# A change to a kernel

A Trainium2 kernel in raw Bass. Each change is traced through the code before it is run; then its result is given, and at the end why.

## The inputs

From the reference program:

~~~python
kernel_name = 'mk_recurrent_d2_jaxref_r8_5fe01c'
~~~

The reference program's inputs, by name, type and shape:

~~~text
L0_attn_x: float32 [32, 256, 128]
L0_attn_time_decay: float32 [128, 1]
L0_attn_time_first: float32 [128, 1]
L0_attn_time_mix: float32 [1, 1, 128]
L0_attn_Wk: float32 [128, 128]
L0_attn_Wv: float32 [128, 128]
L0_attn_Wr: float32 [128, 128]
L0_attn_Wo: float32 [128, 128]
L0_ffn_k0: bool [256, 512]
L0_ffn_k1: bool [512, 512]
L0_ffn_k2: bool [512, 128]
L0_ffn_s0: float32 []
L0_ffn_s1: float32 []
L0_ffn_s2: float32 []
L1_attn_W_in: float32 [128, 512]
L1_attn_conv_w: float32 [256, 1, 4]
L1_attn_conv_b: float32 [256]
L1_attn_W_x: float32 [256, 288]
L1_attn_W_dt: float32 [16, 256]
L1_attn_b_dt: float32 [256]
L1_attn_W_out: float32 [256, 128]
L1_ffn_shared_up: float32 [2, 64, 128]
L1_ffn_shared_down: float32 [2, 128, 64]
L1_ffn_routed_up: float32 [16, 64, 128]
L1_ffn_routed_down: float32 [16, 128, 64]
L1_ffn_router_w: float32 [16, 128]
~~~

## The kernel

This version passes the check below. Parts that the changes do not touch are left out, as marked.

~~~python
from contextlib import ExitStack
import math
import concourse.bass as bass
from concourse import mybir
ALU = mybir.AluOpType
ACT = mybir.ActivationFunctionType
AX = mybir.AxisListType
F32 = mybir.dt.float32
F16 = mybir.dt.float16
BF16 = mybir.dt.bfloat16
U8 = mybir.dt.uint8
P = 128
EPS = 1e-5
ARENA = 25 * 1024
WK_EPS = 1e-9
K_CAP = 60.0
SP_CAP = 30.0
XS = 2.0 ** 11
W0S = 2.0 ** -4
W1S = 2.0 ** -9
FS = 4.0 * 2.0 ** 2
ZS = 2.0 ** -21
SEM_NAMES = """
x_loaded wq_loaded wr_loaded k0_loaded mix_loaded scal_loaded wa_loaded wk_loaded wb_loaded ident_ready const_ready rank_clear signs_ready chan_ready chain mix_ready w1_ready signs_used k0_joined const_done
square_turned square_ready absmax_ready absmax_turned absmax_diag absmax_spread absmax_all scales_ready prep_turned prep_high prep_out prep_sbuf
bn_done
a_stat a_vareps a_rstd a_centred a_xn a_xnT a_prev a_xh a_xm a_xl a_k a_v a_r a_ek a_ekm a_kv a_scanK a_scanV
# ... lines 28 to 33 left out
def build(nc, A, out):
    B, T, C = A["L0_attn_x"].shape
    SEQ = 512 // T
    N = SEQ * T
    J = N // P
    G = B * T // N
    F = A["L0_ffn_k0"].shape[1]
    FC = F // P
    POOLED = 2
    DI = A["L1_attn_W_in"].shape[1] // 2
    IC = DI // P
    DS = A["L1_attn_W_dt"].shape[0]
    TAPS = A["L1_attn_conv_w"].shape[2]
    NR, E, _ = A["L1_ffn_routed_up"].shape
    NS = A["L1_ffn_shared_up"].shape[0]
    TOP_K = 4
    UC = (NS + NR) * E // P
    RC = NR * E // P
    assert G % 2 == 0
    GP = 3
    GV = RC - GP
    I_IN, I_UP, I_RW, I_WX, I_DT, I_CW, I_CB = range(7)
    NSC = 7
    XC_S, C_FAC, B_FAC, D_FAC = range(4)
    x_d = A["L0_attn_x"].rearrange("b t c -> (b t) c").rearrange("(g p j) c -> g p (j c)", p=P, j=J)
    out_d = out.rearrange("b t c -> (b t) c").rearrange("(g p j) c -> g p (j c)", p=P, j=J)
    with ExitStack() as ctx:
        def sb(name, shape, dt=F32):
            return ctx.enter_context(nc.sbuf_tensor(name, shape, dt))
        sem = {n: ctx.enter_context(nc.semaphore(n)) for n in SEM_NAMES}
        bank = [ctx.enter_context(nc.psum_tensor(f"bank{i}", [P, 512], F32)) for i in range(8)]
        x_all = sb("x_all", [P, G * N])
        ident = sb("ident", [P, P])
        ones = sb("ones", [P, P])
        neghalf = sb("neghalf", [P, J])
        epsc = sb("epsc", [P, J])
        wsq = sb("wsq", [P, 4, P])
        k0_u = sb("k0_u", [P, 2, F], U8)
        k1_u = sb("k1_u", [P, FC, F], U8)
        k2_u = sb("k2_u", [P, FC, P], U8)
        scal = sb("scal", [P, 3])
        chan = sb("chan", [P, 3])
        w_in = sb("w_in", [P, 2 * DI])
        cw = sb("cw", [P, IC, TAPS])
        cb = sb("cb", [P, IC])
        bdt = sb("bdt", [P, IC])
        wx = sb("wx", [P, IC, 2 * DS + DI])
        wdt = sb("wdt", [P, DI])
        w_out = sb("w_out", [P, IC, P])
        up_n = sb("up_n", [P, UC, P])
        dn_n = sb("dn_n", [P, UC, P])
        rw_n = sb("rw_n", [NR, P])
        wsqT = sb("wsqT", [P, 4, P])
        w0 = sb("w0", [P, F], F16)
        w0d = sb("w0d", [P, F])
        w1 = sb("w1", [P, FC, F], F16)
        w2 = sb("w2", [P, FC, P], F16)
        sg_ = sb("sg_", [P, 2])
        sab = sb("sab", [P, 2])
        w0c = sb("w0c", [P, 1])
        w1c = sb("w1c", [P, 2])
        c3 = sb("c3", [P, 4])
        tch = sb("tch", [P, 4])
        dec = sb("dec", [P, T])
        upH = sb("upH", [P, UC * P], F16)
        upL = sb("upL", [P, UC * P], F16)
        rwH = sb("rwH", [P, NR], F16)
        rwL = sb("rwL", [P, NR], F16)
        w_inH = sb("w_inH", [P, 2 * DI], F16)
        w_inL = sb("w_inL", [P, 2 * DI], F16)
        amax = sb("amax", [P, NSC])
        amx = sb("amx", [P, 1])
        adiag = sb("adiag", [P, NSC])
        pow2 = sb("pow2", [P, NSC])
        wsc = sb("wsc", [P, NSC])
        inv = sb("inv", [P, NSC])
        xinv = sb("xinv", [P, 3])
        bnd = sb("bnd", [P, 2])
        fac = sb("fac", [P, 4])
        cws = sb("cws", [P, IC, TAPS])
        dnT = sb("dnT", [P, UC * P])
        wcH = sb("wcH", [P, IC, DI], F16)
        wcL = sb("wcL", [P, IC, DI], F16)
        wbs = sb("wbs", [P, IC])
        s1 = sb("s1", [P, IC, DS + 1])
        s1W = sb("s1W", [P, IC, P], F16)
        s2W = sb("s2W", [P, DI], F16)
        s2B = sb("s2B", [P, P], F16)
        st = sb("st", [P, J, 6])
        mv = sb("mv", [P, J, 2])
        ve = sb("ve", [P, J])
        rstd = sb("rstd", [P, J])
        xn = sb("xn", [P, J, P])
        xh = sb("xh", [P, N], F16)
        xl = sb("xl", [P, N], F16)
        xh_ = sb("xh_", [P, N], F16)
        xl_ = sb("xl_", [P, N], F16)
        thf = sb("thf", [P, N])
        gp = sb("gp", [P, N])
        sg = sb("sg", [P, N])
        prev = sb("prev", [P, SEQ, T])
        Pk = sb("Pk", [P, SEQ, T + 1])
        Pv = sb("Pv", [P, SEQ, T + 1])
        pe_ = sb("pe_", [P, J, NR + TOP_K])
        arena = sb("arena", [P, ARENA])
        used = {0: 0, 1: 0}
        def tile(layer, shape, dt=F32):
            size = math.prod(shape[1:]) * (2 if dt in (F16, BF16) else 4) // 4
            flat = arena[0:shape[0], used[layer]:used[layer] + size]
            used[layer] += size
            flat = flat if dt == F32 else flat.bitcast(dt)
            names = "abcd"[:len(shape) - 1]
            if len(names) == 1:
                return flat
            return flat.rearrange(f"p ({' '.join(names)}) -> p {' '.join(names)}", **dict(zip(names, shape[1:])))
        xm = tile(0, [P, N])
        ek = tile(0, [P, N])
# ... lines 151 to 177 left out
        gate = tile(1, [P, N])
        act = tile(1, [P, UC, N])
        prod = tile(1, [P, RC, N])
        xdt = tile(1, [P, IC, N])
# ... lines 182 to 186 left out
        H = tile(1, [P, IC, N])
# ... lines 188 to 202 left out
        loads_b = [
            (w_in[:, :], A["L1_attn_W_in"]),
            (cw[:, :, :], A["L1_attn_conv_w"].rearrange("(k p) a t -> p k (a t)", p=P)),
            (cb[:, :], A["L1_attn_conv_b"].rearrange("(k p) -> p k", p=P)),
            (bdt[:, :], A["L1_attn_b_dt"].rearrange("(k p) -> p k", p=P)),
            (wx[:, :, :], A["L1_attn_W_x"].rearrange("(k p) m -> p k m", p=P)),
            *((wdt[r + 1:r + 1 + DS, :], A["L1_attn_W_dt"]) for r in range(0, P, 32)),
            (w_out[:, :, :], A["L1_attn_W_out"].rearrange("(k p) m -> p k m", p=P)),
            (up_n[:, 0, :], A["L1_ffn_shared_up"].rearrange("s e h -> (s e) h")),
            (up_n[:, 1:UC, :], A["L1_ffn_routed_up"].rearrange("r e h -> (r e) h").rearrange("(p k) h -> p k h", k=RC)),
            (dn_n[:, 0, :].rearrange("h (s e) -> h s e", e=E), A["L1_ffn_shared_down"].rearrange("s h e -> h s e")),
            (dn_n[:, 1:UC, :].rearrange("h k (r e) -> h (k r) e", e=E),
             A["L1_ffn_routed_down"].rearrange("r h e -> h r e")),
            (rw_n[:, :], A["L1_ffn_router_w"]),
        ]
        WQ_ALL, WR_ALL, WS_ALL, WA_ALL, WK_ALL, WB_ALL = (
# ... lines 219 to 225 left out
        UB, NB = len(up_b), len(up_b) + len(dn_b)
# ... lines 227 to 233 left out
        def after(eng, semaphore, value):
            if not (isinstance(value, int) and value <= 0):
                eng.wait_ge(semaphore, value)
        def has(n):
            return not isinstance(n, int) or 0 <= n < G
        def at_most(n):
            return min(n, G) if isinstance(n, int) else n
        def bodies(eng, body, between={}):
            def peeled(n):
                body(n)
                if n in between:
                    between[n]()
            for n in range(3):
                peeled(n)
            with eng.Fori(3, G - 1) as n:
                body(n)
            for n in range(G - 1, G + 2):
                peeled(n)
        def paired(eng, body):
            for n in range(3):
                body(n, n % 2)
            with eng.Fori(0, (G - 4) // 2) as i:
                body(2 * i + 3, 1)
                body(2 * i + 4, 0)
            for n in range(G - 1, G + 2):
                body(n, n % 2)
        TAP_ORDER = ((0, 0), (0, 1), (1, 0), (0, 2), (1, 1), (1, 2))
        CONV_AT = {kt: i + 1 for i, kt in enumerate(TAP_ORDER)}
        CONV_DONE = [CONV_AT[k, TAPS - 2] for k in range(IC)]
        def xs_of(n):
            return x_all[:, bass.ds(n * N, N)]
        def seqs(ap):
            return ap.rearrange("p (s t) -> p s t", s=SEQ)
        @block.sync
        def _(sp):
# ... lines 269 to 277 left out
            for dst, src in loads_b:
                sp.dma_start(dst, src, allow_slow_non_contiguous=dst.shape[1] == IC).then_inc(sem["wb_loaded"], 16)
            with sp.Fori(2, G) as n:
                sp.wait_ge(sem["x_loaded"], n * 16)
                sp.dma_start(xs_of(n), x_d[bass.ds(n, 1)].rearrange("g p f -> (g p) f")).then_inc(sem["x_loaded"], 16)
            def store(n):
                sp.wait_ge(sem["b_out"], n + 1)
                dst = out_d[n] if isinstance(n, int) else out_d[bass.ds(n, 1)].rearrange("g p f -> (g p) f")
                sp.dma_start(dst, xs_of(n)).then_inc(sem["stored"], 16)
# ... lines 287 to 292 left out
        def _(pool):
            g = nc.gpsimd
            for dst, src in loads_k:
                pool.dma_start(dst, src).then_inc(sem["wk_loaded"], 16)
            g.memset(ident[:, :], 0.0).then_inc(sem["const_ready"], 1)
            pool.wait_ge(sem["const_ready"], 1)
            g.affine_select(out=ident[:, :], in_=ident[:, :], compare_op=ALU.not_equal, fill=1.0, base=0,
                            pattern=[[-1, P]], channel_multiplier=1).then_inc(sem["ident_ready"], 1)
            g.memset(epsc[:, :], EPS).then_inc(sem["const_ready"], 1)
            g.memset(neghalf[:, :], -0.5).then_inc(sem["const_ready"], 1)
            pool.wait_ge(sem["const_ready"], 3)
            def spread_of_rows(n, ph):
                pool.wait_ge(sem[ph + "stat"], n + 1)
                g.tensor_tensor(ve[:, :], mv[:, :, 1], epsc[:, :], ALU.add).then_inc(sem[ph + "vareps"], 1)
                pool.wait_ge(sem[ph + "vareps"], n + 1)
                g.tensor_tensor(rstd[:, :], ve[:, :], neghalf[:, :], ALU.pow).then_inc(sem[ph + "rstd"], 1)
            def normalise_step(n, ph, step):
                if step == 0:
                    spread_of_rows(n, ph)
                elif step == 1:
                    after(pool, sem[ph + "xnT"], n)
                    g.tensor_tensor(xn[:, :, :], xs_of(n).rearrange("p (j c) -> p j c", j=J),
                                    mv[:, :, 0:1].to_broadcast([P, J, P]), ALU.subtract).then_inc(sem[ph + "centred"], 1)
                else:
                    pool.wait_ge(sem[ph + "rstd"], n + 1)
                    pool.wait_ge(sem[ph + "centred"], n)
                    g.tensor_tensor(xn[:, :, :], xn[:, :, :], rstd[:, :].unsqueeze(2).to_broadcast([P, J, P]),
                                    ALU.mult).then_inc(sem[ph + "xn"], 1)
            def normalise(n, ph):
                for step in range(3):
                    normalise_step(n, ph, step)
            spread_of_rows(0, "a_")
            g.memset(wdt[:, :], 0.0).then_inc(sem["rank_clear"], 1)
            g.memset(s1W[:, :, :], 0.0).then_inc(sem["rank_clear"], 1)
            g.memset(s2B[:, :], 0.0).then_inc(sem["rank_clear"], 1)
            g.memset(ones[:, :], 1.0).then_inc(sem["const_ready"], 1)
            g.memset(prev[:, :, 0:1], 0.0).then_inc(sem["const_ready"], 1)
            g.memset(Pk[:, :, 0:1], 0.0).then_inc(sem["const_ready"], 1)
            g.memset(Pv[:, :, 0:1], 0.0).then_inc(sem["const_ready"], 1)
            g.memset(amax[:, :], 0.0).then_inc(sem["const_ready"], 1)
            g.memset(pe_[:, :, NR:], -1.0).then_inc(sem["const_ready"], 1)
            pool.wait_ge(sem["wk_loaded"], WK_ALL)
            pool.wait_ge(sem["w1_ready"], 1)
            g.tensor_scalar(w1[:, :, :], k1_u[:, :, :], w1c[:, 0:1], w1c[:, 1:2], ALU.mult, ALU.add)
            g.tensor_scalar(w2[:, :, :], k2_u[:, :, :], 2.0, -1.0, ALU.mult, ALU.add).then_inc(sem["w1_ready"], 1)
            def layer0(n):
                f, m = n, n - 1
                if has(m):
                    for j in range(POOLED):
                        pool.wait_ge(sem["a_hi1"], FC * m + j + 1)
                        g.tensor_tensor(hl[:, 1, j, :], relu[:, j, :], hh[:, 1, j, :], ALU.subtract).then_inc(sem["a_low"], 1)
                    pool.wait_ge(sem["a_rec"], m + 1)
                    pool.wait_ge(sem["a_ysr"], m + 1)
                    after(pool, sem["a_s"], m)
                    g.tensor_tensor(ya[:, :], ysr[:, :], rec[:, :], ALU.mult).then_inc(sem["a_y"], 1)
                if has(f) and has(f + 1):
                    normalise(f + 1, "a_")
                if has(f):
                    pool.wait_ge(sem["a_wkc"], f + 1)
                    pool.wait_ge(sem["a_scanK"], f + 1)
                    g.tensor_tensor(seqs(wk[:, :]), seqs(wkc[:, :]), Pk[:, :, 0:T], ALU.add).then_inc(sem["a_wk"], 1)
                    pool.wait_ge(sem["a_kvc"], f + 1)
                    pool.wait_ge(sem["a_scanV"], f + 1)
                    g.tensor_tensor(seqs(wkv[:, :]), seqs(kvc[:, :]), Pv[:, :, 0:T], ALU.add).then_inc(sem["a_wkv"], 1)
                    pool.wait_ge(sem["a_wkv"], f + 1)
                    pool.wait_ge(sem["a_sr"], f + 1)
                    g.tensor_tensor(ysr[:, :], wkv[:, :], sr[:, :], ALU.mult).then_inc(sem["a_ysr"], 1)
            bodies(pool, layer0, {G - 1: lambda: spread_of_rows(0, "b_")})
            def spread_gates(n):
                wide = [P, J, NR, P // NR]
                pool.wait_ge(sem["b_gt"], n + 1)
                pool.wait_ge(sem["b_rs"], n + 1)
                after(pool, sem["b_gtT"], n)
                g.tensor_tensor(gx[:, :, :, :], gt[:, :, :].unsqueeze(3).to_broadcast(wide),
                                rs[:, :].unsqueeze(2).unsqueeze(3).to_broadcast(wide), ALU.mult).then_inc(sem["b_gx"], 1)
            def layer1(n):
                f, m = n, n - 1
                if has(m):
                    for c in range(GP):
                        pool.wait_ge(sem["b_act"], UC * m + c + 2)
                        after(pool, sem["b_down"], UC * m)
                        pool.wait_ge(sem["b_gate"], m + 1)
                        g.tensor_tensor(prod[:, c, :], act[:, c + 1, :], gate[:, :], ALU.mult).then_inc(sem["b_actp"], 1)
                if has(f) and has(f + 1):
                    spread_of_rows(f + 1, "b_")
                if has(f):
                    spread_gates(f)
            bodies(pool, layer1)
        @block.scalar
        def _(actv):
            a = nc.scalar
            actv.dma_start(*load_mix).then_inc(sem["mix_loaded"], 16)
            for dst, src in loads_s:
                actv.dma_start(dst, src).then_inc(sem["scal_loaded"], 16)
            for dst, src in loads_a:
                actv.dma_start(dst, src).then_inc(sem["wa_loaded"], 16)
            def square_out(half):
                actv.wait_ge(sem["square_turned"], half + 1)
                a.activation(wsqT[:, 2 * half:2 * half + 2, :].rearrange("p a b -> p (a b)"),
                             (b_S, b_F)[half][:, 0:2 * P], ACT.Copy).then_inc(sem["square_ready"], 1)
            square_out(0)
            actv.wait_ge(sem["scal_loaded"], WS_ALL)
            a.activation(sg_[:, :], scal[:, 0:2], ACT.Sign).then_inc(sem["signs_ready"], 1)
            actv.wait_ge(sem["mix_ready"], 1)
            def channel_factors():
                actv.wait_ge(sem["wa_loaded"], WA_ALL)
                a.activation(tch[:, 0:1], chan[:, 0:1], ACT.Exp).then_inc(sem["chan_ready"], 1)
                actv.wait_ge(sem["chan_ready"], 1)
                a.activation(tch[:, 1:2], tch[:, 0:1], ACT.Exp, scale=-1.0).then_inc(sem["chan_ready"], 1)
                a.activation(tch[:, 2:3], chan[:, 1:2], ACT.Exp).then_inc(sem["chan_ready"], 1)
                square_out(1)
            def high(layer, n, j):
                actv.wait_ge(sem[("a_z0", "a_z1")[layer]], FC * n + j + 1)
                if layer:
                    after(actv, sem["a_f"], n)
                src = b_Z[layer][j][:, :]
                if layer and j < POOLED:
                    after(actv, sem["a_low"], POOLED * n)
                    a.activation(relu[:, j, :], src, ACT.Relu).then_inc(sem["a_relu"], 1)
                    actv.wait_ge(sem["a_relu"], POOLED * n + j + 1)
                    src = relu[:, j, :]
                a.activation(hh[:, layer, j, :], src, ACT.Relu).then_inc(sem[("a_hi0", "a_hi1")[layer]], 1)
            def layer0(n):
                f, m = n, n - 1
                if has(f):
                    actv.wait_ge(sem["a_xnT"], f + 1)
                    after(actv, sem["a_xm"], f)
                    a.activation(prev[:, :, 1:T], seqs(b_T[:, :])[:, :, 0:T - 1], ACT.Copy,
                                 scale=tch[:, 3:4]).then_inc(sem["a_prev"], 1)
                    after(actv, sem["a_z0"], FC * f)
                    a.activation(xh[:, :], b_T[:, :], ACT.Copy, scale=XS).then_inc(sem["a_xh"], 1)
                    if isinstance(f, int) and f == 0:
                        channel_factors()
                if has(m):
                    high(1, m, 0)
                    high(1, m, 1)
                if has(f):
                    actv.wait_ge(sem["a_k"], f + 1)
                    after(actv, sem["a_ekm"], f)
                    a.activation(ek[:, :], b_K[:, :], ACT.Exp).then_inc(sem["a_ek"], 1)
                if has(m):
                    high(1, m, 2)
                if isinstance(f, int) and f == 0:
                    for j in range(FC):
                        high(0, 0, j)
                if has(f):
                    actv.wait_ge(sem["a_ekm"], f + 1)
                    after(actv, sem["a_wk"], f)
                    a.activation(wkc[:, :], ekm[:, :], ACT.Copy, scale=tch[:, 2:3], bias=WK_EPS).then_inc(sem["a_wkc"], 1)
                if has(m):
                    high(1, m, 3)
                if has(f):
                    actv.wait_ge(sem["a_kv"], f + 1)
                    after(actv, sem["a_wkv"], f)
                    a.activation(kvc[:, :], kv[:, :], ACT.Copy, scale=tch[:, 2:3]).then_inc(sem["a_kvc"], 1)
                    actv.wait_ge(sem["a_r"], f + 1)
                    a.activation(thr[:, :], b_RX[:, :], ACT.Tanh, scale=0.5).then_inc(sem["a_thr"], 1)
                    if not (isinstance(f, int) and f == 0):
                        high(0, f, 0)
                    actv.wait_ge(sem["a_thr"], f + 1)
                    after(actv, sem["a_ysr"], f)
                    a.activation(sr[:, :], thr[:, :], ACT.Copy, scale=0.5, bias=0.5).then_inc(sem["a_sr"], 1)
                    if not (isinstance(f, int) and f == 0):
                        high(0, f, 1)
                        high(0, f, 2)
                        high(0, f, 3)
                if has(m):
                    actv.wait_ge(sem["a_f"], m + 1)
                    after(actv, sem["a_gp"], m)
                    if isinstance(m, int) and m == 0:
                        actv.wait_ge(sem["const_done"], 2)
                    a.activation(thf[:, :], b_F[:, :], ACT.Tanh, scale=c3[:, 2:3]).then_inc(sem["a_thf"], 1)
            def weights():
                turned_high(0)
                actv.wait_ge(sem["scales_ready"], 1)
                for i in range(UB):
                    actv.wait_ge(sem["prep_turned"], i + 1)
                    w = min(UC * P - 4 * i * P, 4 * P)
                    last = a.activation(upH[:, 4 * i * P:4 * i * P + w], (b_K, b_V)[i % 2][:, 0:w], ACT.Copy,
                                        scale=wsc[:, I_UP:I_UP + 1])
                    if i == UB - 1:
                        last = a.activation(rwH[:, :], (b_K, b_V)[i % 2][:, w:w + NR], ACT.Copy, scale=wsc[:, I_RW:I_RW + 1])
                    last.then_inc(sem["prep_high"], 1)
            def turned_high(n, par=0, ps=q_T):
                actv.wait_ge(sem["b_xnT"], n + 1)
                after(actv, sem["b_up"], UC * (n - 1))
                a.activation((xh, xh_)[par][:, :], ps[:, :], ACT.Copy, scale=XS).then_inc(sem["b_xh"], 1)
            bodies(actv, layer0, {G: weights})
            GELU_SET, EXP_SET, SILU_SET = "gelu_and_others", "natural_log_exp_and_others", "silu_and_others"
            def layer1(n, par):
                f, m, t = n, n - 1, n - 2
                def gates_out():
                    actv.wait_ge(sem["b_gtT"], f + 1)
                    after(actv, sem["b_actg"], GV * f)
                    after(actv, sem["b_actp"], GP * f)
                    a.activation(gate[:, :], q_Q[:, :], ACT.Copy).then_inc(sem["b_gate"], 1)
                def ffn_silu():
                    actv.wait_ge(sem["b_down"], UC * (t + 1))
                    after(actv, sem["b_sg"], t)
                    a.activation(gp[:, :], q_F[:, :], ACT.Silu).then_inc(sem["b_g"], 1)
                def conv_input(k):
                    actv.wait_ge(sem["b_xin"], IC * f + k + 1)
                    after(actv, sem["b_conv"], IC * f * (TAPS - 1))
                    after(actv, sem["b_xc"], IC * f)
                    a.activation(u[:, k, :], q_U[k][:, :], ACT.Identity, scale=cws[:, k, TAPS - 1:TAPS],
                                 bias=cb[:, k:k + 1]).then_inc(sem["b_u0"], 1)
                def res_silu(k):
                    actv.wait_ge(sem["b_res"], IC * f + k + 1)
                    if has(t):
                        actv.wait_ge(sem["b_cr"], IC * t + k + 1)
                    a.activation(r[:, par, k, :], (q_T, q_S)[k][:, :], ACT.Silu,
                                 scale=xinv[:, I_IN:I_IN + 1]).then_inc(sem["b_r"], 1)
                def high_z():
                    actv.wait_ge(sem["b_z"], m + 1)
                    after(actv, sem["b_b"], m)
                    a.activation(z[:, :], q_D[0][:, :], ACT.Copy, scale=ZS).then_inc(sem["b_zh"], 1)
                def step_size(k):
                    actv.wait_ge(sem["b_d"], IC * m + k + 1)
                    after(actv, sem["b_delta"], IC * m)
                    a.activation(xdt[:, k, :], q_D[1 - k][:, :], ACT.Identity, scale=fac[:, D_FAC:D_FAC + 1],
                                 bias=bdt[:, k:k + 1]).then_inc(sem["b_xdt"], 1)
                def conv_silu(k):
                    actv.wait_ge(sem["b_conv"], IC * f * (TAPS - 1) + CONV_DONE[k])
                    if has(t):
                        actv.wait_ge(sem["b_bx"], IC * t + IC)
                    a.activation(xc[:, par, k, :], u[:, k, :], ACT.Silu).then_inc(sem["b_xc"], 1)
                def exponential(k):
                    actv.wait_ge(sem["b_xdt"], IC * m + k + 1)
                    a.activation(e_[:, k, :], xdt[:, k, :], ACT.Exp).then_inc(sem["b_e"], 1)
                def logarithm(k):
                    actv.wait_ge(sem["b_em"], IC * m + k + 1)
                    a.activation(e_[:, k, :], e_[:, k, :], ACT.Ln, bias=1.0).then_inc(sem["b_ln"], 1)
                def high_xc(k):
                    actv.wait_ge(sem["b_xc"], IC * f + k + 1)
                    after(actv, sem["b_c"], IC * f)
                    a.activation(xch[:, k, :], xc[:, par, k, :], ACT.Copy, scale=fac[:, XC_S:XC_S + 1]).then_inc(sem["b_xch"], 1)
                def gelu(c):
                    actv.wait_ge(sem["b_up"], UC * f + c + 1)
                    if has(m):
                        if c > GP:
                            actv.wait_ge(sem["b_actg"], GV * m + c - GP)
                        elif c:
                            actv.wait_ge(sem["b_actp"], GP * m + c)
                        else:
                            actv.wait_ge(sem["b_down"], UC * m + 1)
                    a.activation(act[:, c, :], q_U[(c + 1) % 2][:, :], ACT.Gelu, scale=xinv[:, I_UP:I_UP + 1]).then_inc(sem["b_act"], 1)
                if has(t):
                    ffn_silu()
# ... lines 541 to 559 left out
                if has(f):
                    actv.wait_ge(sem["b_lg"], f + 1)
                    after(actv, sem["b_gt"], f)
                    a.activation(pe_[:, :, 0:NR], lg[:, :, :], ACT.Exp, scale=xinv[:, I_RW:I_RW + 1]).then_inc(sem["b_pe"], 1)
                    high_xc(0)
                if has(m):
# ... lines 566 to 581 left out
        def _(dve):
            v = nc.vector
            steps = [0]
            def link(ins):
                steps[0] += 1
                ins.then_inc(sem["chain"], 1)
                dve.wait_ge(sem["chain"], steps[0])
            def row_stats(n):
                for j in range(J):
                    last = v.bn_stats(st[:, j, :], x_all[:, bass.ds(n * N + j * P, P)])
                last.then_inc(sem["bn_done"], 1)
            def row_moments(ready):
                for j in range(J):
                    last = v.bn_aggr(mv[:, j, :], st[:, j, :])
                last.then_inc(ready, 1)
# ... lines 597 to 600 left out
            def links(*instructions):
                for ins in instructions:
                    steps[0] += 1
                    ins.then_inc(sem["chain"], 1)
                dve.wait_ge(sem["chain"], steps[0])
            dve.wait_ge(sem["mix_loaded"], 16)
            v.tensor_scalar(tch[:, 3:4], chan[:, 2:3], -1.0, 1.0, ALU.mult, ALU.add).then_inc(sem["mix_ready"], 1)
            def normalised(n, ph):
                dve.wait_ge(sem[ph + "rstd"], n + 1)
                after(dve, sem[ph + "xnT"], n)
                for j in range(J):
                    last = v.tensor_scalar(xn[:, j, :], x_all[:, bass.ds(n * N + j * P, P)], mv[:, j, 0:1],
                                           rstd[:, j:j + 1], ALU.subtract, ALU.mult)
                last.then_inc(sem[ph + "xn"], 1)
# ... lines 615 to 619 left out
            v.tensor_scalar(w0c[:, :], sg_[:, 0:1], 2.0 * W0S, None, ALU.mult).then_inc(sem["signs_used"], 1)
            dve.wait_ge(sem["const_ready"], 5)
            dve.wait_ge(sem["k0_loaded"], 16)
            v.tensor_tensor(w0d[:, :], k0_u[:, 0, :], k0_u[:, 1, :], ALU.subtract).then_inc(sem["k0_joined"], 1)
            def signed_weights():
                dve.wait_ge(sem["signs_used"], 1)
                dve.wait_ge(sem["k0_joined"], 1)
                links(v.tensor_scalar(w0[:, :], w0d[:, :], w0c[:, 0:1], None, ALU.mult),
                      v.tensor_tensor(c3[:, 0:1], sab[:, 0:1], sab[:, 1:2], ALU.mult))
                v.scalar_tensor_tensor(c3[:, 1:2], c3[:, 0:1], FS, scal[:, 2:3], ALU.mult,
                                       ALU.mult).then_inc(sem["const_done"], 1)
            def decays():
                dve.wait_ge(sem["const_ready"], 7)
                dve.wait_ge(sem["chan_ready"], 3)
                dve.wait_ge(sem["const_done"], 1)
                v.tensor_scalar(c3[:, 2:3], c3[:, 1:2], 0.5, None, ALU.mult)
                v.tensor_scalar(dec[:, 0:P], ones[:, :], tch[:, 1:2], None, ALU.mult)
                v.tensor_scalar(dec[:, P:T], ones[:, 0:T - P], tch[:, 1:2], None, ALU.mult).then_inc(sem["const_done"], 1)
            def low(layer, n, j):
                dve.wait_ge(sem[("a_hi0", "a_hi1")[layer]], FC * n + j + 1)
                v.scalar_tensor_tensor(hl[:, layer, j, :], b_Z[layer][j][:, :], 0.0, hh[:, layer, j, :],
                                       ALU.max, ALU.subtract).then_inc(sem[("a_lo0", "a_lo1")[layer]], 1)
            def layer0(n):
                f, m, t = n, n - 1, n - 2
                ahead = has(f) and has(f + 1)
                if has(f):
                    dve.wait_ge(sem["a_xh"], f + 1)
                    after(dve, sem["a_r"], f)
                    v.scalar_tensor_tensor(xm[:, :], b_T[:, :], chan[:, 2:3], prev[:, :, :].rearrange("p s t -> p (s t)"),
                                           ALU.mult, ALU.add).then_inc(sem["a_xm"], 1)
                    if isinstance(f, int) and f == 0:
                        v.scalar_tensor_tensor(xl[:, :], b_T[:, :], XS, xh[:, :], ALU.mult,
                                               ALU.subtract).then_inc(sem["a_xl"], 1)
                        signed_weights()
                    if ahead:
# ... lines 655 to 657 left out
                        dve.wait_ge(sem["bn_done"], f + 2)
                    if not (isinstance(f, int) and f == 0):
                        dve.wait_ge(sem["a_z0"], FC * f)
                        v.scalar_tensor_tensor(xl[:, :], b_T[:, :], XS, xh[:, :], ALU.mult,
# ... lines 662 to 671 left out
                if has(f):
# ... lines 673 to 678 left out
                    v.tensor_tensor(kv[:, :], ekm[:, :], b_V[:, :], ALU.mult).then_inc(sem["a_kv"], 1)
                if isinstance(f, int) and f == 0:
                    for j in range(FC):
                        low(0, 0, j)
                    decays()
                    dve.wait_ge(sem["const_done"], 2)
                if has(m):
                    v.reciprocal(rec[:, N // 2:], wk[:, N // 2:]).then_inc(sem["a_rec"], 1)
                    low(1, m, 2)
                    low(1, m, 3)
                if has(f):
                    after(dve, sem["a_wk"], f)
                    for s in range(SEQ):
                        last = v.tensor_tensor_scan(Pk[:, s, 1:], dec[:, :], ekm[:, s * T:(s + 1) * T], 0.0,
                                                    ALU.mult, ALU.add)
                    last.then_inc(sem["a_scanK"], 1)
                if isinstance(f, int) and f == 1:
                    largest()
                if has(f):
                    dve.wait_ge(sem["a_kv"], f + 1)
                    after(dve, sem["a_wkv"], f)
                    for s in range(SEQ):
                        last = v.tensor_tensor_scan(Pv[:, s, 1:], dec[:, :], kv[:, s * T:(s + 1) * T], 0.0,
                                                    ALU.mult, ALU.add)
                    last.then_inc(sem["a_scanV"], 1)
                if has(f) and not (isinstance(f, int) and f == 0):
                    low(0, f, 0)
                    low(0, f, 1)
                    low(0, f, 2)
                    low(0, f, 3)
                if has(m):
                    dve.wait_ge(sem["a_thf"], m + 1)
                    after(dve, sem["a_sg"], m)
                    v.scalar_tensor_tensor(gp[:, :], thf[:, :], 1.0, b_F[:, :], ALU.add, ALU.mult).then_inc(sem["a_gp"], 1)
                    dve.wait_ge(sem["a_gp"], m + 1)
                    dve.wait_ge(sem["a_s"], m + 1)
                    after(dve, sem["a_sgT"], m)
                    v.scalar_tensor_tensor(sg[:, :], b_S[:, :], c3[:, 2:3], gp[:, :], ALU.mult, ALU.mult).then_inc(sem["a_sg"], 1)
            def magnitudes():
                flat = "p a b -> p (a b)"
                dve.wait_ge(sem["wb_loaded"], WB_ALL)
                dve.wait_ge(sem["const_ready"], 9)
                for i, w in ((I_IN, w_in[:, :]), (I_UP, up_n[:, :, :].rearrange(flat)), (I_RW, rw_n[:, :]),
                             (I_WX, wx[:, :, :].rearrange(flat)), (I_DT, wdt[:, :]),
                             (I_CW, cw[:, :, :].rearrange(flat)), (I_CB, cb[:, :])):
                    v.tensor_reduce(amax[0:w.shape[0], i:i + 1], w, AX.X, ALU.max,
                                    apply_absolute_value=True).then_inc(sem["absmax_ready"], 1)
            def largest():
                dve.wait_ge(sem["absmax_turned"], 1)
                link(v.tensor_reduce(amx[0:NSC, :], b_S[0:NSC, 0:P], AX.X, ALU.max))
                v.tensor_scalar(adiag[0:NSC, :], ident[0:NSC, 0:NSC], amx[0:NSC, 0:1], None,
                                ALU.mult).then_inc(sem["absmax_diag"], 1)
            def col(t, i):
                return t[:, i:i + 1]
            def scales():
                flat = "p a b -> p (a b)"
                dve.wait_ge(sem["absmax_spread"], 1)
                v.tensor_copy(amax[:, :], b_RX[:, 0:NSC]).then_inc(sem["absmax_all"], 1)
                dve.wait_ge(sem["absmax_all"], 1)
                def pow2_of(dst, src):
                    return v.tensor_scalar(dst.bitcast(mybir.dt.int32), src.bitcast(mybir.dt.int32), 0x7F800000,
                                           None, ALU.bitwise_and)
                links(v.scalar_tensor_tensor(col(bnd, 0), col(amax, I_CW), float(TAPS * P), col(amax, I_IN), ALU.mult, ALU.mult),
                      v.tensor_reduce(wbs[:, :], wx[:, :, DS:2 * DS], AX.X, ALU.add))
                links(v.tensor_tensor(col(bnd, 0), col(bnd, 0), col(amax, I_CB), ALU.add),
                      v.tensor_scalar(pow2[:, :], amax[:, :], 1e-12, None, ALU.max))
                links(v.tensor_scalar(col(bnd, 0), col(bnd, 0), 1e-12, None, ALU.max), pow2_of(pow2[:, :], pow2[:, :]))
                links(pow2_of(col(bnd, 1), col(bnd, 0)),
                      v.tensor_scalar(inv[:, :], pow2[:, :], 2.0 ** -13, None, ALU.mult))
                links(v.tensor_scalar(col(bnd, 1), col(bnd, 1), 2.0 ** -13, None, ALU.mult),
                      v.reciprocal(wsc[:, :], inv[:, :]),
                      v.tensor_scalar(xinv[:, :], inv[:, 0:3], 1.0 / XS, None, ALU.mult))
                links(v.reciprocal(col(fac, XC_S), col(bnd, 1)),
                      v.tensor_tensor(col(fac, C_FAC), col(inv, I_WX), col(bnd, 1), ALU.mult),
                      v.tensor_scalar(cws[:, :, :].rearrange(flat), cw[:, :, :].rearrange(flat), col(xinv, I_IN), None,
                                      ALU.mult))
                v.tensor_scalar(col(fac, B_FAC), col(fac, C_FAC), DS / ZS, None, ALU.mult)
                v.scalar_tensor_tensor(col(fac, D_FAC), col(fac, C_FAC), 1.0 / ZS, col(inv, I_DT),
                                       ALU.mult, ALU.mult).then_inc(sem["scales_ready"], 1)
            def matrices():
                flat = "p a b -> p (a b)"
                dve.wait_ge(sem["scales_ready"], 1)
                dve.wait_ge(sem["a_xn"], G)
# ... lines 762 to 765 left out
                def halves(high, low, src, factor):
                    link(v.tensor_scalar(high, src, factor, None, ALU.mult))
                    return v.scalar_tensor_tensor(low, src, factor, high, ALU.mult, ALU.subtract)
                halves(w_inH[:, :], w_inL[:, :], w_in[:, :], col(wsc, I_IN))
                halves(wcH[:, :, :], wcL[:, :, :], wx[:, :, 2 * DS:], col(wsc, I_WX))
                dve.wait_ge(sem["rank_clear"], 3)
                links(v.tensor_scalar(s1[:, :, 0], wbs[:, :], 1.0 / DS, None, ALU.mult),
                      v.tensor_copy(s1[:, :, 1:], wx[:, :, 0:DS]),
                      v.tensor_scalar(s2W[:, :], wdt[:, :], col(wsc, I_DT), None, ALU.mult))
                for r in (0, 32, 64, 96):
                    last = v.tensor_scalar(s1W[:, :, r:r + DS + 1], s1[:, :, :], col(wsc, I_WX), None, ALU.mult)
                links(last)
                v.scalar_tensor_tensor(s1W[:, :, 96:96 + DS + 1], s1[:, :, :], col(wsc, I_WX), s1W[:, :, 96:96 + DS + 1],
                                       ALU.mult, ALU.subtract)
                v.scalar_tensor_tensor(s2W[64:96, :], wdt[64:96, :], wsc[64:96, I_DT:I_DT + 1], s2W[64:96, :],
                                       ALU.mult, ALU.subtract)
                for r in (0, 32, 96):
                    last = v.memset(s2B[r:r + 1, :], 1.0)
                last.then_inc(sem["prep_sbuf"], 1)
            def turned_matrices():
                flat = "p a b -> p (a b)"
                turned_low(0)
                for i in range(NB):
                    ps = (b_K, b_V)[i % 2]
                    b = i if i < UB else i - UB
                    w = min(UC * P - 4 * b * P, 4 * P)
                    part = slice(4 * b * P, 4 * b * P + w)
                    if i < UB:
                        dve.wait_ge(sem["prep_high"], i + 1)
                        last = v.scalar_tensor_tensor(upL[:, part], ps[:, 0:w], col(wsc, I_UP), upH[:, part],
                                                      ALU.mult, ALU.subtract)
                    else:
                        dve.wait_ge(sem["prep_turned"], i + 1)
                        last = v.tensor_copy(dnT[:, part], ps[:, 0:w])
                    if i == UB - 1:
                        last = v.scalar_tensor_tensor(rwL[:, :], ps[:, w:w + NR], col(wsc, I_RW), rwH[:, :],
                                                      ALU.mult, ALU.subtract)
                    last.then_inc(sem["prep_out"], 1)
            def turned_low(n, par=0, ps=q_T):
                dve.wait_ge(sem["b_xh"], n + 1)
                after(dve, sem["b_up"], UC * (n - 1))
                v.scalar_tensor_tensor((xl, xl_)[par][:, :], ps[:, :], XS, (xh, xh_)[par][:, :], ALU.mult, ALU.subtract).then_inc(sem["b_xl"], 1)
            bodies(dve, layer0, {0: magnitudes, 1: scales, G - 1: matrices, G: turned_matrices})
# ... lines 809 to 822 left out
            def gates(n):
                dve.wait_ge(sem["b_rep"], n + 1)
                v.tensor_tensor(gt[:, :, :], pe_[:, :, 0:NR], rep[:, :, 0:NR], ALU.subtract).then_inc(sem["b_gt"], 1)
            def conv(n, k, t):
                if t == 0:
                    dve.wait_ge(sem["b_u0"], IC * n + k + 1)
                else:
                    dve.wait_ge(sem["b_conv"], IC * n * (TAPS - 1) + CONV_AT[k, t - 1])
                back = TAPS - 1 - t
                uk = seqs(u[:, k, :])[:, :, back:]
                v.scalar_tensor_tensor(uk, seqs(q_U[k][:, :])[:, :, 0:T - back], cws[:, k, t:t + 1], uk, ALU.mult, ALU.add)\
                    .then_inc(sem["b_conv"], 1)
            def layer1(n, par):
                f, m, t = n, n - 1, n - 2
                ahead = has(f) and has(f + 1)
                def gated(c):
                    dve.wait_ge(sem["b_act"], UC * m + c + 2)
                    after(dve, sem["b_down"], UC * m)
                    dve.wait_ge(sem["b_gate"], m + 1)
                    v.tensor_tensor(prod[:, c, :], act[:, c + 1, :], gate[:, :],
                                    ALU.mult).then_inc(sem["b_actg"], 1)
                def low_z():
                    dve.wait_ge(sem["b_zh"], m + 1)
                    v.scalar_tensor_tensor(z[32:64, :], q_D[0][32:64, :], ZS, z[32:64, :], ALU.mult,
                                           ALU.subtract).then_inc(sem["b_zl"], 1)
                def cap(k):
                    dve.wait_ge(sem["b_e"], IC * m + k + 1)
                    v.tensor_scalar(e_[:, k, :], e_[:, k, :], math.exp(SP_CAP), None, ALU.min).then_inc(sem["b_em"], 1)
                def softplus(k):
                    dve.wait_ge(sem["b_ln"], IC * m + k + 1)
                    v.tensor_tensor(delta[:, k, :], xdt[:, k, :], e_[:, k, :], ALU.max).then_inc(sem["b_delta"], 1)
                def output_weight(k):
                    dve.wait_ge(sem["b_c"], IC * m + k + 1)
                    dve.wait_ge(sem["b_r"], IC * m + k + 1)
                    after(dve, sem["b_y"], IC * m)
                    v.scalar_tensor_tensor(cr[:, k, :], q_D[1 - k][:, :], fac[:, C_FAC:C_FAC + 1], r[:, 1 - par, k, :],
                                           ALU.mult, ALU.mult).then_inc(sem["b_cr"], 1)
                def low_xc(k):
                    dve.wait_ge(sem["b_xch"], IC * f + k + 1)
                    v.scalar_tensor_tensor(xcl[:, k, :], xc[:, par, k, :], fac[:, XC_S:XC_S + 1], xch[:, k, :],
                                           ALU.mult, ALU.subtract).then_inc(sem["b_xcl"], 1)
                def scan_input(k):
                    v.scalar_tensor_tensor(bx[:, k, :], q_T[:, :], fac[:, B_FAC:B_FAC + 1], xc[:, 1 - par, k, :],
                                           ALU.mult, ALU.mult).then_inc(sem["b_bx"], 1)
                def state(k):
                    dve.wait_ge(sem["b_bx"], IC * m + k + 1)
                    dve.wait_ge(sem["b_delta"], IC * m + k + 1)
                    after(dve, sem["b_y"], IC * m)
                    for s in range(SEQ):
                        w = slice(s * T, (s + 1) * T)
                        last = v.tensor_tensor_scan(H[:, k, w], delta[:, k, w], bx[:, k, w], 0.0, ALU.mult, ALU.add)
                    last.then_inc(sem["b_scan"], 1)
                def output(k):
                    dve.wait_ge(sem["b_cr"], IC * m + k + 1)
                    dve.wait_ge(sem["b_scan"], IC * m + k + 1)
                    after(dve, sem["b_s"], m)
                    v.tensor_tensor(yb[:, k, :], H[:, k, :], cr[:, k, :], ALU.mult).then_inc(sem["b_y"], 1)
# ... lines 880 to 944 left out
        def _(pe):
            def mm(ps, lhsT, rhs, start=True, stop=True):
                return nc.tensor.matmul(ps, lhsT, rhs, start=start, stop=stop)
            def split3(ps, wh, wl, h, l):
                mm(ps, wh, h, True, False)
                mm(ps, wh, l, False, False)
                return mm(ps, wl, h, False, True)
            def turn_rows(ps):
                for j in range(J):
                    last = nc.tensor.transpose(ps[:, j::J], xn[:, j, :], ident[:, :])
                return last
            def turn_back(ps):
                for j in range(J):
                    last = nc.tensor.transpose(ps[:, j * P:(j + 1) * P], sg[:, j::J], ident[:, :])
                return last
            pe.wait_ge(sem["wq_loaded"], WQ_ALL)
            pe.wait_ge(sem["ident_ready"], 1)
            def square_turned(half):
                for i in range(2):
                    last = nc.tensor.transpose((b_S, b_F)[half][:, i * P:(i + 1) * P], wsq[:, 2 * half + i, :], ident[:, :])
                last.then_inc(sem["square_turned"], 1)
            square_turned(0)
            def layer0(n):
                f, m, t = n, n - 1, n - 2
                def hidden0(j):
                    if j < 2:
                        pe.wait_ge(sem[("a_ek", "a_kv")[j]], f + 1)
                    elif has(m):
                        pe.wait_ge(sem["a_lo1"], (FC - POOLED) * m + j - POOLED + 1)
                    mm(b_Z[0][j][:, :], w0[:, j * P:(j + 1) * P], xh[:, :], True, False)
                    mm(b_Z[0][j][:, :], w0[:, j * P:(j + 1) * P], xl[:, :], False, True).then_inc(sem["a_z0"], 1)
                def hidden1(j):
                    if j < 2:
                        pe.wait_ge(sem["a_lo0"], FC * m + FC)
                    else:
                        pe.wait_ge(sem["a_relu"], POOLED * m + j - 1)
                    for k in range(FC):
                        w = w1[:, k, j * P:(j + 1) * P]
                        mm(b_Z[1][j][:, :], w, hh[:, 0, k, :], k == 0, False)
                        last = mm(b_Z[1][j][:, :], w, hl[:, 0, k, :], False, k == FC - 1)
                    last.then_inc(sem["a_z1"], 1)
# ... lines 986 to 1015 left out
                if isinstance(f, int) and f == 1:
                    pe.wait_ge(sem["absmax_ready"], NSC)
                    pe.wait_ge(sem["square_ready"], 1)
                    nc.tensor.transpose(b_S[0:NSC, 0:P], amax[:, :], ident[:, :]).then_inc(sem["absmax_turned"], 1)
                if has(f):
                    if has(t):
# ... lines 1022 to 1049 left out
            def weights():
                pe.wait_ge(sem["b_xn"], 1)
                turn_rows(q_T).then_inc(sem["b_xnT"], 1)
                for i, batch in enumerate(batches):
                    if i >= 2:
                        pe.wait_ge(sem["prep_out"], i - 1)
                    col = 0
                    for src, width in batch:
                        rows, cols = src.shape[0], src.shape[1]
                        last = nc.tensor.transpose((b_K, b_V)[i % 2][0:cols, col:col + rows], src, ident[0:rows, 0:rows])
                        col += rows
                    last.then_inc(sem["prep_turned"], 1)
            bodies(pe, layer0, {G: weights})
            def xc_product(ps, wh, wl, i):
                w = slice(i * P, (i + 1) * P)
                for k in range(IC):
                    mm(ps[:, :], wh[:, k, w], xch[:, k, :], k == 0, False)
                    mm(ps[:, :], wh[:, k, w], xcl[:, k, :], False, False)
                    last = mm(ps[:, :], wl[:, k, w], xch[:, k, :], False, k == IC - 1)
                return last
            DOWN_BEHIND = {1: 5, 3: 6, 6: 7, 7: 8}
            def layer1(n, par):
                f, m, t = n, n - 1, n - 2
                XH, XL = (xh, xh_)[par], (xl, xl_)[par]
                def product_in(ps, i):
                    w = slice(i * P, (i + 1) * P)
                    return split3(ps[:, :], w_inH[:, w], w_inL[:, w], XH[:, :], XL[:, :])
                def conv_in(i):
                    if has(m):
                        pe.wait_ge(sem["b_act"], UC * m + UC - 1 + i)
                    product_in(q_U[i], i).then_inc(sem["b_xin"], 1)
                def residual_in(i):
                    if i == 0:
                        after(pe, sem["b_bx"], IC * m)
                    elif has(t):
                        pe.wait_ge(sem["b_sg"], t + 1)
                    product_in((q_T, q_S)[i], IC + i).then_inc(sem["b_res"], 1)
                def low_rank():
                    after(pe, sem["b_cr"], IC * m)
                    for k in range(IC):
                        mm(q_D[0][:, :], s1W[:, k, :], xch[:, k, :], k == 0, False)
                        last = mm(q_D[0][:, :], s1W[:, k, :], xcl[:, k, :], False, k == IC - 1)
                    last.then_inc(sem["b_z"], 1)
                def steps(i):
                    pe.wait_ge(sem["b_zl"], m + 1)
                    mm(q_D[1 - i][:, :], s2W[:, i * P:(i + 1) * P], z[:, :]).then_inc(sem["b_d"], 1)
                def output_weights(i):
                    pe.wait_ge(sem["b_xdt"], IC * m + i + 1)
                    xc_product(q_D[1 - i], wcH, wcL, i).then_inc(sem["b_c"], 1)
                def expert_in(c):
                    if c >= 2:
                        pe.wait_ge(sem["b_act"], UC * f + c - 1)
                    else:
                        pe.wait_ge(sem["b_conv"], IC * f * (TAPS - 1) + CONV_DONE[1 - c])
                    w = slice(c * P, (c + 1) * P)
                    split3(q_U[(c + 1) % 2][:, :], upH[:, w], upL[:, w], XH[:, :], XL[:, :]).then_inc(sem["b_up"], 1)
                def expert_out(c):
                    if c > GP:
                        pe.wait_ge(sem["b_actg"], GV * m + c - GP)
                    elif c:
                        pe.wait_ge(sem["b_actp"], GP * m + c)
                    else:
                        pe.wait_ge(sem["b_act"], UC * m + 1)
                        after(pe, sem["b_g"], m)
                    h = prod[:, c - 1, :] if c else act[:, 0, :]
                    mm(q_F[:, :], dnT[:, c * P:(c + 1) * P], h, c == 0, c == UC - 1).then_inc(sem["b_down"], 1)
                def gates_turned():
                    pe.wait_ge(sem["b_gx"], f + 1)
                    pe.wait_ge(sem["b_lg"], f + 1)
                    if has(t):
                        pe.wait_ge(sem["b_out"], t + 1)
                    for j in range(J):
                        last = nc.tensor.transpose(q_Q[:, j::J], gx[:, j, :, :].rearrange("p r i -> p (r i)"), ident[:, :])
                    last.then_inc(sem["b_gtT"], 1)
# ... lines 1124 to 1188 left out
_INS = ["L0_attn_x", "L0_attn_time_decay", "L0_attn_time_first", "L0_attn_time_mix", "L0_attn_Wk", "L0_attn_Wv",
# ... lines 1190 to 1193 left out
def kernel(**inputs):
# ... lines 1195 to 1200 left out
    for name in _INS:
# ... lines 1202 to 1205 left out
        args[name] = nc.dram_tensor(f"in_{name}", a.shape, _mybir.dt.from_np(a.dtype), kind="ExternalInput").ap()
    out = nc.dram_tensor("out_0", inputs["L0_attn_x"].shape, F32, kind="ExternalOutput").ap()
# ... lines 1208 to 1211 left out
~~~

## The check

Each version is built for the chip and then run in the instruction-level simulator with its race detector on. The run must end, and the outputs must be finite and agree with the reference within bounds. A version can fail by a data race, a semaphore race, a deadlock, NaN or inf, wrong values, a read of memory that it has not written, or a refusal by the build. The simulator fills memory that was never written with NaN and refuses most reads of bytes that still belong to an earlier tile. The race detector takes semaphore waits and drains, with what follows from them, as order. Queue order serves between TensorE's matmuls and transposes, except in the row-tile case below; on another engine it does not order a compute instruction's write after an earlier compute instruction's read, whatever the distance. It also counts as data races, when nothing orders them, two engines on one PSUM bank and 32-partition quadrant, reads included; two matmuls from different row tiles of one tiling mode into one bank and quadrant; and two Pool instructions in which different Q7 cores both read or both write the same 16 partitions, the cores being counted from each operand's start partition. A wait on an engine's compute instruction covers its earlier compute instructions. Most reads of SBUF or PSUM bytes last written under another tensor's name are refused, padding included.

## Change 1, to the kernel above

~~~diff
--- before.py
+++ after.py
@@ -102,6 +102,7 @@
         w_inH = sb("w_inH", [P, 2 * DI], F16)
         w_inL = sb("w_inL", [P, 2 * DI], F16)
         amax = sb("amax", [P, NSC])
+        absw = sb("absw", [P, (UC + 1) * P + DI])
         amx = sb("amx", [P, 1])
         adiag = sb("adiag", [P, NSC])
         pow2 = sb("pow2", [P, NSC])
@@ -412,6 +413,14 @@
                     actv.wait_ge(sem["a_relu"], POOLED * n + j + 1)
                     src = relu[:, j, :]
                 a.activation(hh[:, layer, j, :], src, ACT.Relu).then_inc(sem[("a_hi0", "a_hi1")[layer]], 1)
+            def bounds():
+                flat = "p a b -> p (a b)"
+                actv.wait_ge(sem["wb_loaded"], WB_ALL)
+                actv.wait_ge(sem["const_ready"], 9)
+                for i, w, at in ((I_UP, up_n[:, :, :].rearrange(flat), 0), (I_RW, rw_n[:, :], UC * P),
+                                 (I_DT, wdt[:, :], (UC + 1) * P)):
+                    a.activation(absw[0:w.shape[0], at:at + w.shape[1]], w, ACT.Abs,
+                                 accum_out=amax[0:w.shape[0], i:i + 1]).then_inc(sem["absmax_ready"], 1)
             def layer0(n):
                 f, m = n, n - 1
                 if has(f):
@@ -430,6 +439,8 @@
                     actv.wait_ge(sem["a_k"], f + 1)
                     after(actv, sem["a_ekm"], f)
                     a.activation(ek[:, :], b_K[:, :], ACT.Exp).then_inc(sem["a_ek"], 1)
+                if isinstance(f, int) and f == 1:
+                    bounds()
                 if has(m):
                     high(1, m, 2)
                 if isinstance(f, int) and f == 0:
@@ -718,8 +729,7 @@
                 flat = "p a b -> p (a b)"
                 dve.wait_ge(sem["wb_loaded"], WB_ALL)
                 dve.wait_ge(sem["const_ready"], 9)
-                for i, w in ((I_IN, w_in[:, :]), (I_UP, up_n[:, :, :].rearrange(flat)), (I_RW, rw_n[:, :]),
-                             (I_WX, wx[:, :, :].rearrange(flat)), (I_DT, wdt[:, :]),
+                for i, w in ((I_IN, w_in[:, :]), (I_WX, wx[:, :, :].rearrange(flat)),
                              (I_CW, cw[:, :, :].rearrange(flat)), (I_CB, cb[:, :])):
                     v.tensor_reduce(amax[0:w.shape[0], i:i + 1], w, AX.X, ALU.max,
                                     apply_absolute_value=True).then_inc(sem["absmax_ready"], 1)
~~~

### Trace

1. The diff, hunk by hunk.
 - A new SBUF tensor `absw`, `[P, (UC + 1) * P + DI]` in fp32.
 - A new ScalarE function `bounds()`: it waits on `wb_loaded` and `const_ready`, then runs three `ACT.Abs` activations with `accum_out` into `amax` columns I_UP, I_RW and I_DT, each raising `absmax_ready` by 1.
 - A call of `bounds()` in ScalarE `layer0` at f == 1, after the `ek` activation and before `high(1, m, 2)`.
 - The VectorE `magnitudes` loop loses I_UP, I_RW and I_DT and keeps I_IN, I_WX, I_CW and I_CB.

2. Shapes of `absw`. The three writes cover columns 0 to UC*P, UC*P to (UC+1)*P, and (UC+1)*P to (UC+1)*P+DI. `rw_n` is [NR, P], so its width is P; `wdt` is [P, DI]. The regions are disjoint and end exactly at the tensor's width. `DOWN_BEHIND` reaches 8, which suggests UC = 9; with DI = 256 (IC = 2 from `TAP_ORDER`) this is 1536 words, 6 KiB per partition. G is `B * T // N` = 16; the SBUF total is not formed here. Nothing reads `absw`, so its contents harm nobody.

3. Operand legality. Inputs and outputs are SBUF fp32, starting at partition 0. The Trainium skill says an ACTIVATE can give an accumulator output that adds the fp32 results along the free dimension, and that abs is a filler function in every table set. The accumulator output is [128,1] or [NR,1], matching the input's partitions.

4. Do the inputs exist? `up_n`, `rw_n` and `wdt` come from `loads_b`, all counted on `wb_loaded`, and `actv.wait_ge(sem["wb_loaded"], WB_ALL)` is the same wait VectorE uses. The rows of `wdt` between the loaded ones come from `g.memset(wdt[:, :], 0.0)` on Pool. Counting `const_ready`: ident 1, epsc 2, neghalf 3, ones 4, prev 5, Pk 6, Pv 7, amax 8, pe_ 9. The wait for 9 covers the earlier `wdt` memset and the `amax` memset. The remaining rows of column I_RW therefore hold 0.0 before PE transposes `amax`.

5. Can the two engines collide on `amax`? VectorE writes the columns of I_IN = 0, I_WX = 3, I_CW = 5, I_CB = 6; ScalarE writes I_UP = 1, I_RW = 2, I_DT = 4. No byte is shared. The Pool memset is before both through `const_ready` 9.

6. Is `absmax_ready` ambiguous? VectorE now raises it 4 times and ScalarE 3 times: 7 in all, and `pe.wait_ge(sem["absmax_ready"], NSC)` asks for 7. Only all seven increments together can meet it, whichever engine comes first. The total still agrees with NSC.

7. Later overwriting of `amax`: `v.tensor_copy(amax[:, :], b_RX[:, 0:NSC])` waits on `absmax_spread`. That spread needs `adiag`, made by `largest()` after `absmax_turned`, which the PE raises on the transpose that followed the wait for 7. ScalarE's three writes therefore precede the copy through a semaphore chain. Removing three reductions from VectorE removes no wait: both of its waits in `magnitudes` remain.

8. Can the new position close a cycle? Before, all seven increments came between VectorE's n = 0 and n = 1. Now ScalarE reaches `bounds()` at n = 1 only after `a_xnT` >= 2, `high(1, 0, 0)` and `high(1, 0, 1)` (`a_z1` >= 1 and 2), and `a_k` >= 2. Meanwhile the PE, at its own n = 1, stops for the seventh increment. Are the turn of rows, `hidden1(0)`, `hidden1(1)` and the K product of f = 1 issued before that stop?

9. The PE lines 986 to 1015 before the stop and 1022 to 1049 after it are left out, so this cannot be settled by direct quotation. The printed text gives hints. The stop comes after some thirty left-out lines, and right after it stands `if has(f):` / `if has(t):`, which looks like a guard on a bank shared with a group two steps back. `b_RX`, whose R product ScalarE consumes only in `thr`, well after `ek`, would suit such a guard. K is consumed first (`ek`), so it most likely lies in the earlier part. Nothing printed shows it behind the stop.

10. The other engines in that loop. VectorE at n = 1 meets `largest()` only after `scanK`; its `xm` for f = 1, which K needs, is at the head of its body. `a_lo0` = 4, which `hidden1(0)` needs, was raised at VectorE n = 0 by `low(0, 0, j)`. Pool's memsets and SP's `loads_b` do not wait for ScalarE's n = 1 in the printed lines. `hidden1(2)` needs `a_relu` 1, which ScalarE raises in `high(1, 0, 0)` before `bounds()`. None of these closes a cycle.

11. Values: the columns change from a maximum of |w| to a sum of |w|. `largest()` takes the maximum over partitions, `pow2_of` keeps its power of two, `wsc` = 2^13 / pow2 and `inv` is its reciprocal. Each user multiplies by `wsc` and later by `inv`: `xinv` I_UP in `gelu`, `xinv` I_RW in `pe_`, `col(inv, I_DT)` in D_FAC. Power-of-two scales cancel exactly. `bnd` uses only I_CW and I_IN, still maxima, and C_FAC uses I_WX, also a maximum.

12. Does the smaller scale cost fp16 precision? The sum is at least the maximum, so no overflow. Over 1152 elements of similar size the sum is a few hundred times the maximum: the largest scaled weight falls from about 2^13 to about 2^4 or 2^5. Its low half is about 2^-7, far above the fp16 subnormal step of 2^-24; the pair still keeps some 22 bits for typical weights. For `wdt` the ratio over 256 elements is smaller. Products accumulate in fp32. An all-zero row gives 0, and the 1e-12 floor on `pow2` stands.

13. Neighbours on ScalarE: `ek` writes `ek`, and `high(1, m, 2)` writes `hh`; neither touches `absw` or `amax`. The three activations read different inputs and write different bytes, so no dependence runs among them.

14. Weighing. The riskiest new access is ScalarE's write of `amax` columns that the PE transposes; `pe.wait_ge(sem["absmax_ready"], NSC)` with exactly seven increments closes it. The substitution of a sum for a maximum is a looser bound that cancels. The residue is a possible hang from the unprinted PE order before the wait, which the printed lines do not show. The forecast is that the version passes.

Verdict before the run: it passes the check (chance of passing: 75 in 100).

### Result

The version passed the check. It also gave the right result on a Trainium2 chip.

## Why change 1 passed

A near version failed with a data race:

~~~text
RaceCondition: Single-core race (core 0)
WRITE(absw) without proper synchronization with prior op WRITE(absw) which is Activation instruction #31, but this WRITE is only synchronized with Activation instructions through #28.
Prior Instruction I-475 : ACT Activation wait:S[const_ready]>=9 out=[dt.float32@absw_set:[[1152, 128], [1, 1152]], dt.float32@amax_set+1:[[7, 128], [1, 1]]] in=[dt.float32@up_n_set:[[1152, 128], [1, 1152]], 0, 1, 0] func=ActivationFunctionType.Abs  update:S[absmax_ready]++1
[cut]
~~~

From that version to this one:

~~~diff
--- before.py
+++ after.py
@@ -103,5 +103,5 @@
         w_inL = sb("w_inL", [P, 2 * DI], F16)
         amax = sb("amax", [P, NSC])
-        absw = sb("absw", [P, UC * P])
+        absw = sb("absw", [P, (UC + 1) * P + DI])
         amx = sb("amx", [P, 1])
         adiag = sb("adiag", [P, NSC])
@@ -418,6 +418,7 @@
                 actv.wait_ge(sem["wb_loaded"], WB_ALL)
                 actv.wait_ge(sem["const_ready"], 9)
-                for i, w in ((I_UP, up_n[:, :, :].rearrange(flat)), (I_RW, rw_n[:, :]), (I_DT, wdt[:, :])):
-                    a.activation(absw[0:w.shape[0], 0:w.shape[1]], w, ACT.Abs,
+                for i, w, at in ((I_UP, up_n[:, :, :].rearrange(flat), 0), (I_RW, rw_n[:, :], UC * P),
+                                 (I_DT, wdt[:, :], (UC + 1) * P)):
+                    a.activation(absw[0:w.shape[0], at:at + w.shape[1]], w, ACT.Abs,
                                  accum_out=amax[0:w.shape[0], i:i + 1]).then_inc(sem["absmax_ready"], 1)
             def layer0(n):
~~~

The weak place is the scratch output of the three new `ACT.Abs` activations. They follow one another on ScalarE with no wait between them; each only raises `absmax_ready`. What keeps them apart is `absw[0:w.shape[0], at:at + w.shape[1]]` with `at` equal to 0, `UC * P` and `(UC + 1) * P`, in a tensor of `(UC + 1) * P + DI` columns. The three column ranges touch and never overlap.

In the near version every write began at column 0 of a tensor `UC * P` wide. The message names Activation instruction #31, I-475, which wrote all 1152 columns from `up_n`. A later WRITE(absw), ordered only through Activation #28, falls on those bytes. That write is not named; it is likely the `rw_n` activation that follows. Both shown hunks, the width and the offsets, remove this overlap.

The deciding rule: two ScalarE writes to the same bytes need a wait or an explicit drain between them, although nothing reads `absw`. The Trainium skill calls the ScalarE queue strict FIFO. The near version on the chip: not run.

The `accum_out` columns of `amax` are also distinct, and four VectorE plus three ScalarE increments make the seven that `NSC` asks for.

The trace in hindsight. Step 2 decided it ("The regions are disjoint") and step 13 applied it to the neighbouring activations, though step 14 ranked the `amax` columns as the riskier access.

Step 11 is false in "`bnd` uses only I_CW and I_IN": `col(amax, I_CB)` is added to it as well, so three columns feed it. VectorE still reduces all three by maximum, so its conclusion stands.

Step 2's inferred UC = 9 is borne out by the message: 1152 / 128 = 9. Steps 8 and 9 left the PE order before its wait for seven to unprinted lines, and step 9 guessed at it; the pass settles that no hang arises there in the simulator, and the chip run gave the right result too.

To carry over. When several ScalarE activations with no wait between them are given a throwaway output so that only `accum_out` matters, check that their output ranges are disjoint; the race detector reports overlapping writes even if nobody reads them.
